# A change to a kernel

A Trainium2 kernel in Tile for eight cores. Each change is traced through the code before it is run; then its result is given, and at the end why.

## The inputs

From the reference program:

~~~python
kernel_name = 'mk_adaln_d1_jaxref_r4_884b7f'
~~~

The reference program's inputs, by name, type and shape, before any split over the cores:

~~~text
L0_attn_x: bfloat16 [2, 1024, 512]
L0_attn_Wq: bfloat16 [512, 2048]
L0_attn_Wk: bfloat16 [512, 512]
L0_attn_Wv: bfloat16 [512, 512]
L0_attn_Wo: bfloat16 [2048, 512]
L0_ffn_w_gate_up: bfloat16 [4096, 512]
L0_ffn_w_proj: bfloat16 [512, 2048]
L0_c: bfloat16 [2, 512]
L0_wmod: bfloat16 [512, 3072]
~~~

## The kernel

This version passes the check below.

~~~python
import ml_dtypes
import numpy as np
import concourse.bass as bass
import concourse.tile as tile
from concourse import mybir
BF = mybir.dt.bfloat16
F32 = mybir.dt.float32
AF = mybir.ActivationFunctionType
ALU = mybir.AluOpType
AX = mybir.AxisListType
EIGHT = ("core_a", "core_b", "hbm")
GROUPS = [list(range(8))]
S = 1024
def input_shard_spec():
    return {
        "L0_attn_x": (None, EIGHT, None),
        "L0_attn_Wq": (None, EIGHT),
        "L0_attn_Wk": (None, EIGHT),
        "L0_attn_Wv": (None, EIGHT),
        "L0_ffn_w_gate_up": (EIGHT, None),
        "L0_ffn_w_proj": (None, EIGHT),
        "L0_wmod": (None, EIGHT),
    }
def _tables():
    half = 32
    inv = 1.0 / 10000.0 ** (np.arange(half, dtype=np.float32) / half)
    ang = np.arange(S, dtype=np.float32)[:, None] * inv[None, :].astype(np.float32)
    cos = np.cos(ang).T
    sin = np.sin(ang).T
    c = np.tile(cos, (4, 1))
    s = np.concatenate([-sin, sin, -sin, sin], axis=0)
    ident = np.eye(128, dtype=np.float32)
    perm = ident[:, np.arange(128) ^ 32]
    cst = np.concatenate([ident, perm], axis=1)
    rope = np.concatenate([c, s], axis=1)
    return cst.astype(ml_dtypes.bfloat16), rope.astype(ml_dtypes.bfloat16)
class Steps:
    def __init__(self):
        self.now = 0
        self.due = []
    def later(self, delay, fn):
        self.due.append((self.now + delay, fn))
    def tick(self):
        self.now += 1
        run = [f for t, f in self.due if t <= self.now]
        self.due = [(t, f) for t, f in self.due if t > self.now]
        for f in run:
            f()
    def drain(self):
        while self.due:
            self.tick()
def kernel(tc, ins, outs):
    nc = tc.nc
    x, wq, wk, wv, wo = (ins["L0_attn_" + n] for n in ("x", "Wq", "Wk", "Wv", "Wo"))
    wgu, wpr, cin, wmod = (ins[n] for n in ("L0_ffn_w_gate_up", "L0_ffn_w_proj", "L0_c", "L0_wmod"))
    out = outs[0]
    cst_np, rope_np = _tables()
    cst_d = nc.inline_tensor(cst_np, name="cst_tab")
    rope_d = nc.inline_tensor(rope_np, name="rope_tab")
    V, A, G, T = nc.vector, nc.scalar, nc.gpsimd, nc.tensor
    SYNC = mybir.DependencyInfo(mybir.DependencyClass.Sync, mybir.DependencyReason.DATA)
    st = Steps()
    later = st.later
    with (
        tc.sbuf_pool(name="const", bufs=1) as cp,
        tc.sbuf_pool(name="work", bufs=2) as wp,
        tc.sbuf_pool(name="pw", bufs=4) as pw,
        tc.psum_pool(name="ps_o", bufs=2) as ps_o,
        tc.psum_pool(name="ps_g", bufs=2) as ps_g,
    ):
        s_cm = tc.psum_pool(name="ps_s", bufs=2)
        ps_s = s_cm.__enter__()
        def gbank(dt=F32, shape=(128, 512)):
            return ps_g.tile(list(shape), dt, name="g", tag="g")
        def ctile(shape, dt, name):
            return cp.tile(shape, dt, name=name)
        xs = [ctile([128, 512], BF, f"xs{b}") for b in range(2)]
        cst = ctile([128, 256], BF, "cst")
        c8 = ctile([8, 128], BF, "c8")
        wqkv = ctile([128, 4, 448], BF, "wqkv")
        rope = ctile([128, 2, S], BF, "rope")
        wo_sb = ctile([128, 16, 512], BF, "wo_sb")
        zmine = [ctile([128, 512], BF, f"zm{b}") for b in range(2)]
        zall = [ctile([128, 8, 512], BF, f"za{b}") for b in range(2)]
        mmine = ctile([128, 12], BF, "mmine")
        mall = ctile([128, 8, 12], BF, "mall")
        wg_a = ctile([128, 8, 4, 512], BF, "wg_a")
        wp_a = ctile([128, 8, 2, 512], BF, "wp_a")
        ot = [ctile([128, 8, 256], BF, f"ot{b}") for b in range(2)]
        at = [ctile([128, 8, 256], BF, f"at{b}") for b in range(2)]
        ones = ctile([128, 128], BF, "ones")
        neghalf = ctile([128, 1], F32, "neghalf")
        qT = [[ctile([128, 2, 512], BF, f"qT{b}{h}") for h in range(2)] for b in range(2)]
        kz = [[ctile([128, 2, 512], BF, f"kz{b}{h}") for h in range(2)] for b in range(2)]
        v1 = [[ctile([128, 4, 65], BF, f"v1{b}{h}") for h in range(2)] for b in range(2)]
        mod = ctile([128, 24, 2], F32, "mod")
        gbc = ctile([128, 2, 2, 512], BF, "gbc")
        wb = [ctile([128, 4, 448], BF, f"wb{b}") for b in range(2)]
        ident, perm = cst[:, 0:128], cst[:, 128:256]
        early_cm = tc.sbuf_pool(name="early", bufs=1)
        ep = early_cm.__enter__()
        wm = ep.tile([128, 4, 384], BF, name="wm")
        wg_in = ep.tile([128, 4, 512], BF, name="wg_in")
        wp_in = ep.tile([128, 4, 256], BF, name="wp_in")
        wg_m = ep.tile([128, 4, 512], BF, name="wg_m")
        wp_m = ep.tile([128, 2, 512], BF, name="wp_m")
        shared = [t[:] for t in (*zall, mall, wg_a, wp_a, *at)]
        with (
            tc.manual_schedule(),
            tc.collective(replica_groups=GROUPS, shared_outs=shared, sems=11) as cc,
        ):
            sem = iter(cc.sems)
            def exchange(dst, src, **pat):
                s_ = next(sem)
                inc = cc.remote_dma_broadcast_einops(dst, src, remote_sem=s_, **pat)
                return cc.wait_inc(s_, inc, acquire=[dst])
            nc.sync.dma_start(out=xs[0][:], in_=x[0])
            nc.scalar.dma_start(out=c8[:], in_=cin[:, :].rearrange("b (k p) -> (b k) p", p=128))
            nc.scalar.dma_start(out=cst[:, 0:128], in_=cst_d[:, 0:128])
            nc.sync.dma_start(out=wm[:], in_=wmod[:, :].rearrange("(k p) n -> p k n", p=128))
            nc.scalar.dma_start(out=wg_in[:], in_=wgu[:, :].rearrange("(t p) d -> p t d", p=128))
            nc.sync.dma_start(out=xs[1][:], in_=x[1])
            nc.sync.dma_start(out=wqkv[:, :, 0:256], in_=wq[:, :].rearrange("(k p) n -> p k n", p=128))
            nc.scalar.dma_start(out=wqkv[:, :, 256:320], in_=wk[:, :].rearrange("(k p) n -> p k n", p=128))
            nc.sync.dma_start(out=wqkv[:, :, 320:384], in_=wk[:, :].rearrange("(k p) n -> p k n", p=128))
            nc.scalar.dma_start(out=wqkv[:, :, 384:448], in_=wv[:, :].rearrange("(k p) n -> p k n", p=128))
            zero = ctile([128, 512], BF, "zero")
            V.memset(zero[:], 0.0)
            for b in range(2):
                for h in range(2):
                    V.memset(kz[b][h][64:128, 0, :], 0.0)
                    V.memset(kz[b][h][0:64, 1, :], 0.0)
            G.memset(neghalf[:], -0.5)
            G.memset(ones[:], 1.0)
            for b in range(2):
                for h in range(2):
                    G.memset(v1[b][h][:, :, 64:65], 1.0)
            def warm(n):
                w_ = ps_o.tile([128, 512], F32, name="warm", tag="o")
                for _ in range(n):
                    T.matmul(w_[:], lhsT=zero[:, 0:128], rhs=zero[:], start=True, stop=True)
            def rstd(var_ap, mul, eps, name):
                ve = wp.tile([128, 1], F32, name="ve_" + name, tag="ve")
                V.tensor_scalar(out=ve[:], in0=var_ap, scalar1=mul, scalar2=eps, op0=ALU.mult, op1=ALU.add)
                rs = wp.tile([128, 1], F32, name="rs_" + name, tag="rs")
                G.tensor_tensor(out=rs[:], in0=ve[:], in1=neghalf[:], op=ALU.pow)
                return rs
            def ln_stats(src, name):
                s6 = wp.tile([128, 6], F32, name="st_" + name, tag="st")
                V.bn_stats(out=s6[:], in_=src)
                mv = wp.tile([128, 2], F32, name="mv_" + name, tag="mv")
                V.bn_aggr(out=mv[:], in_=s6[:])
                return mv, rstd(mv[:, 1:2], 1.0, 1e-5, name)
            def ln_apply(src, dst, mv, rs):
                return V.tensor_scalar(out=dst, in0=src, scalar1=mv[:, 0:1], scalar2=rs[:], op0=ALU.subtract, op1=ALU.mult)
            def transpose4(src_chunks):
                pt = gbank(BF, (128, 4, 128))
                for i, s_ in enumerate(src_chunks):
                    T.transpose(pt[:, i, :], s_, ident)
                return pt
            v3 = lambda a: a.rearrange("p (g e) -> p g e", e=64)
            def quant(src, n, name):
                ng = n // 64
                sc = wp.tile([128, 4 * ng], F32, name="sc" + name, tag="sc")
                scb = ctile([128, 4 * ng], BF, "scb" + name)
                th = ctile([128, 4 * ng], F32, "th" + name)
                dst = ep.tile([128, 4, n], BF, name="q" + name)
                ab = [ep.tile([128, n], BF, name="ab" + name, tag="ab", bufs=4) for t in range(4)]
                sg = [ep.tile([128, n], BF, name="sg" + name, tag="sg", bufs=4) for t in range(4)]
                def red(t0, t1):
                    V.tensor_reduce(out=sc[:, t0 * ng:t1 * ng], in_=src[:, t0:t1, :].rearrange("p t (g e) -> p (t g) e", e=64),
                                    axis=AX.X, op=ALU.add, apply_absolute_value=True)
                def scales():
                    V.tensor_scalar(out=scb[:], in0=sc[:], scalar1=1.0 / 64.0, scalar2=1e-8, op0=ALU.mult, op1=ALU.max)
                    V.tensor_scalar(out=th[:], in0=scb[:], scalar1=0.501953125, scalar2=None, op0=ALU.mult)
                def act(t):
                    A.activation(ab[t][:], src[:, t, :], AF.Abs)
                    A.activation(sg[t][:], src[:, t, :], AF.Sign)
                def pool(t):
                    bc = lambda a: a[:, t * ng:(t + 1) * ng].unsqueeze(2).broadcast_to([128, ng, 64])
                    G.tensor_tensor(out=v3(sg[t][:]), in0=v3(sg[t][:]), in1=bc(scb[:]), op=ALU.mult)
                    G.tensor_tensor(out=v3(ab[t][:]), in0=v3(ab[t][:]), in1=bc(th[:]), op=ALU.subtract)
                def fin(t):
                    V.scalar_tensor_tensor(out=dst[:, t, :], in0=ab[t][:], scalar=0.0, in1=sg[t][:], op0=ALU.is_gt, op1=ALU.mult)
                return red, scales, act, pool, fin, dst
            g_red, g_scales, g_act, g_pool, g_fin, qg = quant(wg_in, 512, "g")
            def flip(q_, c, dst):
                pt = transpose4([q_[:, t, c * 128:(c + 1) * 128] for t in range(4)])
                later(1, lambda: A.copy(dst[:, c, :], pt[:].rearrange("p a b -> p (a b)")))
            zt = [wp.tile([128, 512], BF, name=f"z{b}", tag="z") for b in range(2)]
            warm(8)
            m0 = ln_stats(xs[0][:], "a0")
            ln_apply(xs[0][:], zt[0][:], *m0)
            cps = ps_o.tile([128, 8], BF, name="cps", tag="o")
            T.transpose(cps[:], c8[:], ident[0:8, 0:8])
            pt = transpose4([zt[0][:, i * 128:(i + 1) * 128] for i in range(4)])
            ct = ctile([128, 8], BF, "ct")
            V.tensor_copy(ct[:], cps[:])
            cth = ctile([128, 8], F32, "cth")
            A.activation(cth[:], ct[:], AF.Tanh, scale=0.5)
            V.tensor_copy(zmine[0][:], pt[:].rearrange("p a b -> p (a b)"))
            exchange(zall[0][:], zmine[0][:], repeat="R p f -> S p R f")
            cs1 = ctile([128, 8], F32, "cs1")
            V.scalar_tensor_tensor(out=cs1[:], in0=cth[:], scalar=1.0, in1=ct[:], op0=ALU.add, op1=ALU.mult)
            csil = ctile([128, 2, 4], BF, "csil")
            V.tensor_scalar(out=csil[:].rearrange("p b k -> p (b k)"), in0=cs1[:], scalar1=0.5, scalar2=None, op0=ALU.mult)
            mps = ps_o.tile([128, 3, 2], F32, name="mps", tag="o")
            for i in range(3):
                for k in range(4):
                    T.matmul(mps[:, i, :], lhsT=wm[:, k, i * 128:(i + 1) * 128], rhs=csil[:, :, k], start=(k == 0), stop=(k == 3))
            mflat = mps[:].rearrange("p a b -> p (a b)")
            V.tensor_copy(mmine[:, 0:6], mflat)
            m_done = V.tensor_tensor(out=mmine[:, 6:12], in0=mflat, in1=mmine[:, 0:6], op=ALU.subtract)
            exchange(mall[:], mmine[:], repeat="R p f -> S p R f")
            m1 = ln_stats(xs[1][:], "a1")
            warm(15)
            g_red(0, 2)
            ln_apply(xs[1][:], zt[1][:], *m1)
            g_red(2, 4)
            pt1 = transpose4([zt[1][:, i * 128:(i + 1) * 128] for i in range(4)])
            for t in range(3):
                g_act(t)
            A.copy(zmine[1][:], pt1[:].rearrange("p a b -> p (a b)"))
            warm(5)
            def after(dma, inst):
                tc.add_manual_dep(dma.ins, inst.ins.name, SYNC, reason="keep the DMA engines free for the exchange")
            after(nc.sync.dma_start(out=cst[:, 128:256], in_=cst_d[:, 128:256]), m_done)
            after(nc.sync.dma_start(out=rope[:], in_=rope_d[:, :].rearrange("p (t s) -> p t s", t=2)), m_done)
            after(nc.sync.dma_start(out=wp_in[:], in_=wpr[:, :].rearrange("(t p) h -> p t h", p=128)), m_done)
            exchange(zall[1][:], zmine[1][:], repeat="R p f -> S p R f")
            V.tensor_tensor(out=mod[:].rearrange("p (r i) b -> p r (i b)", i=3), in0=mall[:, :, 0:6], in1=mall[:, :, 6:12], op=ALU.add)
            sab = ctile([128, 4, 2], BF, "sab")
            V.tensor_copy(sab[:], mod[:, 0:4, :])
            cap = ctile([128, 4, 2], F32, "cap")
            V.tensor_scalar(out=cap[:], in0=mod[:, 4:8, :], scalar1=1.0, scalar2=None, op0=ALU.add)
            def scale_w(b):
                for k in range(4):
                    if k % 2:
                        A.activation(wb[b][:, k, :], wqkv[:, k, :], AF.Copy, scale=cap[:, k, b:b + 1])
                    else:
                        V.tensor_scalar(out=wb[b][:, k, :], in0=wqkv[:, k, :], scalar1=cap[:, k, b:b + 1], scalar2=None, op0=ALU.mult)
            scale_w(0)
            g_scales()
            g_act(3)
            for t in range(4):
                g_pool(t)
            bps = ps_o.tile([128, 3, 2], F32, name="bps", tag="o")
            for m in range(3):
                for k in range(4):
                    T.matmul(bps[:, m, :], lhsT=wqkv[:, k, m * 128:(m + 1) * 128], rhs=sab[:, k, :], start=(k == 0), stop=(k == 3))
            qb = ctile([128, 3, 2], F32, "qb")
            V.tensor_copy(qb[:], bps[:])
            bvp = ps_o.tile([1, 2, 64], F32, name="bvp", tag="o")
            for b in range(2):
                for k in range(4):
                    T.matmul(bvp[:, b, :], lhsT=sab[:, k, b:b + 1], rhs=wqkv[:, k, 384:448], start=(k == 0), stop=(k == 3))
            bv = ctile([1, 2, 64], BF, "bv")
            V.tensor_copy(bv[:], bvp[:])
            cbp = ctile([128, 4, 2], F32, "cbp")
            gate = ctile([128, 2, 4, 2], F32, "gate")
            def gates():
                V.tensor_scalar(out=cbp[:], in0=mod[:, 16:20, :], scalar1=1.0, scalar2=None, op0=ALU.add)
                for gi, base in ((0, 8), (1, 20)):
                    src = mod[:, base:base + 4, :]
                    gs = wp.tile([128, 4, 2], F32, name=f"gs{gi}", tag="gs")
                    V.tensor_scalar(out=gs[:], in0=src, scalar1=0.0, scalar2=2.0, op0=ALU.is_ge, op1=ALU.mult)
                    ng_ = wp.tile([128, 4, 2], F32, name=f"gn{gi}", tag="gn")
                    V.tensor_scalar(out=ng_[:], in0=src, scalar1=-1.0, scalar2=None, op0=ALU.mult)
                    ga_ = wp.tile([128, 4, 2], F32, name=f"gab{gi}", tag="gab")
                    V.tensor_tensor(out=ga_[:], in0=ng_[:], in1=src, op=ALU.max)
                    V.tensor_scalar(out=ga_[:], in0=ga_[:], scalar1=0.25, scalar2=0.5 if gi else 1.0, op0=ALU.max, op1=ALU.mult)
                    V.scalar_tensor_tensor(out=gate[:, gi, :, :], in0=gs[:], scalar=-1.0, in1=ga_[:], op0=ALU.add, op1=ALU.mult)
            def gate_rows(b, gi):
                dg = wp.tile([128, 4, 128], BF, name="dg", tag="dg")
                for k in range(4):
                    V.tensor_scalar(out=dg[:, k, :], in0=ident, scalar1=gate[:, gi, k, b:b + 1], scalar2=None, op0=ALU.mult)
                def mm():
                    gp = gbank()
                    T.matmul(gp[:], lhsT=ones[:], rhs=dg[:].rearrange("p a b -> p (a b)"), start=True, stop=True)
                    later(1, lambda: A.copy(gbc[:, b, gi, :], gp[:]))
                later(1, mm)
            def qkv_atoms(b, half, on_act):
                za = zall[b]
                r0 = half * 4
                ts = slice(half * 512, half * 512 + 512)
                def qk(m):
                    pp = gbank()
                    for k in range(4):
                        T.matmul(pp[:], lhsT=wb[b][:, k, m * 128:(m + 1) * 128], rhs=za[:, r0:r0 + 4, k * 128:(k + 1) * 128],
                                 start=(k == 0), stop=(k == 3))
                    qs = wp.tile([128, 512], BF, name="qs", tag="qs")
                    t1 = wp.tile([128, 512], BF, name="t1", tag="t1")
                    t2 = wp.tile([128, 512], BF, name="t2", tag="t2")
                    def evac():
                        if on_act:
                            A.activation(qs[:], pp[:], AF.Identity, bias=qb[:, m, b:b + 1])
                        else:
                            V.tensor_scalar(out=qs[:], in0=pp[:], scalar1=qb[:, m, b:b + 1], scalar2=None, op0=ALU.add)
                        later(1, rot)
                    def rot():
                        pr = gbank()
                        T.matmul(pr[:], lhsT=perm, rhs=qs[:], start=True, stop=True)
                        G.tensor_tensor(out=t1[:], in0=qs[:], in1=rope[:, 0, ts], op=ALU.mult)
                        V.tensor_tensor(out=t2[:], in0=pr[:], in1=rope[:, 1, ts], op=ALU.mult)
                        if m < 2:
                            V.tensor_tensor(out=qT[b][half][:, m, :], in0=t1[:], in1=t2[:], op=ALU.add)
                        else:
                            for hf in range(2):
                                ps = slice(64 * hf, 64 * hf + 64)
                                V.tensor_tensor(out=kz[b][half][ps, hf, :], in0=t1[ps, :], in1=t2[ps, :], op=ALU.add)
                    later(1, evac)
                def vv():
                    vp = gbank(F32, (128, 4, 64))
                    for j in range(4):
                        for k in range(4):
                            T.matmul(vp[:, j, :], lhsT=za[:, r0 + j, k * 128:(k + 1) * 128], rhs=wb[b][:, k, 384:448], start=(k == 0), stop=False)
                        T.matmul(vp[:, j, :], lhsT=ones[0:1, :], rhs=bv[:, b, :], start=False, stop=True)
                    later(1, lambda: V.tensor_copy(v1[b][half][:, :, 0:64], vp[:]))
                nop = lambda: None
                return [lambda: qk(2), nop, lambda: qk(0), nop, lambda: qk(1), nop, vv]
            t12 = ctile([128, 2, 512], BF, "t12")
            t22 = [ctile([128, 512], BF, f"t22{h}") for h in range(2)]
            def qkv_all(b):
                za = zall[b]
                def proj(m):
                    pp = ps_s.tile([128, 2, 512], F32, name="pp", tag="s")
                    for k in range(4):
                        for hf in range(2):
                            T.matmul(pp[:, hf, :], lhsT=wb[b][:, k, m * 128:(m + 1) * 128],
                                     rhs=za[:, 4 * hf:4 * hf + 4, k * 128:(k + 1) * 128], start=(k == 0), stop=(k == 3))
                    qs = wp.tile([128, 2, 512], BF, name="qs2", tag="qs2")
                    A.activation(qs[:], pp[:], AF.Identity, bias=qb[:, m, b:b + 1])
                    return qs
                def rot(m, qs):
                    for half in range(2):
                        pr = gbank()
                        T.matmul(pr[:], lhsT=perm, rhs=qs[:, half, :], start=True, stop=True)
                        t1, t2 = t12[:, half, :], t22[half]
                        ts = slice(half * 512, half * 512 + 512)
                        A.copy(t2[:], pr[:])
                        V.tensor_tensor(out=t1, in0=qs[:, half, :], in1=rope[:, 0, ts], op=ALU.mult)
                        V.tensor_tensor(out=t2[:], in0=t2[:], in1=rope[:, 1, ts], op=ALU.mult)
                        if m < 2:
                            V.tensor_tensor(out=qT[b][half][:, m, :], in0=t1, in1=t2[:], op=ALU.add)
                        else:
                            for hf in range(2):
                                ps = slice(64 * hf, 64 * hf + 64)
                                V.tensor_tensor(out=kz[b][half][ps, hf, :], in0=t1[ps], in1=t2[ps, :], op=ALU.add)
                def vv(half):
                    vp = ps_o.tile([128, 4, 64], F32, name="vp", tag="o")
                    for j in range(4):
                        for k in range(4):
                            T.matmul(vp[:, j, :], lhsT=za[:, half * 4 + j, k * 128:(k + 1) * 128], rhs=wb[b][:, k, 384:448], start=(k == 0), stop=False)
                        T.matmul(vp[:, j, :], lhsT=ones[0:1, :], rhs=bv[:, b, :], start=False, stop=True)
                    A.copy(v1[b][half][:, :, 0:64], vp[:])
                s2 = proj(2)
                s0 = proj(0)
                rot(2, s2)
                g_fin(0)
                g_fin(1)
                s1 = proj(1)
                rot(0, s0)
                g_fin(2)
                vv(0)
                rot(1, s1)
                vv(1)
                g_fin(3)
            fst = [{} for _ in range(2)]
            def wo_atoms(b):
                F = fst[b]
                def mm(j0):
                    if j0 == 0:
                        F["wop"] = gbank()
                    for j in range(j0, j0 + 4):
                        T.matmul(F["wop"][:], lhsT=at[b][:, j // 2, (j % 2) * 128:(j % 2) * 128 + 128], rhs=wo_sb[:, j, :],
                                 start=(j == 0), stop=(j == 15))
                    if j0 == 12:
                        later(1, ln2)
                def ln2():
                    x1 = F["x1"] = lp.tile([128, 512], F32, name=f"x1{b}")
                    V.tensor_tensor(out=x1[:], in0=F["wop"][:], in1=gbc[:, b, 0, :], op=ALU.mult)
                    V.tensor_tensor(out=x1[:], in0=x1[:], in1=xs[b][:], op=ALU.add)
                    mv, rs = ln_stats(x1[:], f"f{b}")
                    def fin():
                        z2 = wp.tile([128, 512], BF, name="z2", tag="z")
                        ln_apply(x1[:], z2[:], mv, rs)
                        later(1, lambda: tr(z2))
                    later(1, fin)
                def tr(z2):
                    pt = transpose4([z2[:, i * 128:(i + 1) * 128] for i in range(4)])
                    h2 = F["h2"] = lp.tile([128, 4, 128], BF, name=f"h2{b}")
                    def ev():
                        for k in range(4):
                            V.tensor_scalar(out=h2[:, k, :], in0=pt[:, k, :], scalar1=cbp[:, k, b:b + 1],
                                            scalar2=mod[:, 12 + k, b:b + 1], op0=ALU.mult, op1=ALU.add)
                    later(1, ev)
                return [lambda j=j: mm(j) for j in (0, 4, 8, 12)]
            def gu_atoms(b, wide, sq_eng):
                F = fst[b]
                def half(pg, hc, i0):
                    for i in (i0, i0 + 1):
                        r, o_ = (hc + i) // 4, ((hc + i) % 4) * 128
                        for k in range(4):
                            T.matmul(pg[:, i, :], lhsT=wg_a[:, r, k, o_:o_ + 128], rhs=F["h2"][:, k, :], start=(k == 0), stop=(k == 3))
                def gate_done():
                    pg = F["pg"]
                    th = wp.tile([128, 4, 128], BF, name="th", tag="th")
                    u = F["u"] = wp.tile([128, 4, 128], BF, name="u", tag="u")
                    def a1():
                        A.activation(th[:], pg, AF.Tanh, scale=0.5)
                        later(1, lambda: V.scalar_tensor_tensor(out=u[:], in0=th[:], scalar=1.0, in1=pg, op0=ALU.add, op1=ALU.mult))
                    later(0 if wide else 1, a1)
                def up_done(j):
                    pu, u = F["pu"], F["u"]
                    if j == 0:
                        F["hh"] = lp.tile([128, 16, 128], BF, name=f"hh{b}", tag="hh")
                        F["sq"] = lp.tile([128, 16, 128], BF, name=f"sq{b}", tag="sq")
                    hh, sq = F["hh"], F["sq"]
                    js = slice(4 * j, 4 * j + 4)
                    def a1():
                        V.tensor_tensor(out=hh[:, js, :], in0=u[:], in1=pu, op=ALU.mult)
                        if sq_eng is A:
                            A.activation(sq[:, js, :], hh[:, js, :], AF.Square)
                        else:
                            G.tensor_tensor(out=sq[:, js, :], in0=hh[:, js, :], in1=hh[:, js, :], op=ALU.mult)
                    later(1, a1)
                def atom(j, w):
                    if w % 2 == 0:
                        t_ = wide.tile([128, 4, 128], F32, name="gu", tag="t") if wide else gbank(F32, (128, 4, 128))
                        F["pg" if w == 0 else "pu"] = t_[:]
                    if w < 2:
                        half(F["pg"], 4 * j, 2 * w)
                        if w == 1:
                            gate_done()
                    else:
                        half(F["pu"], 16 + 4 * j, 2 * (w - 2))
                        if w == 3:
                            up_done(j)
                return [lambda j=j, w=w: atom(j, w) for j in range(4) for w in range(4)]
            def zhalf(b, c):
                return zall[b][:].rearrange("p r f -> p (r f)").rearrange("p (c r f) -> p c r f", c=2, r=8)[:, c]
            def proj_atoms(b):
                F = fst[b]
                def mm(c, j0):
                    cs_ = slice(256 * c, 256 * c + 256)
                    if j0 == 0:
                        F["yp", c] = gbank(F32, (128, 256))
                    for j in range(j0, j0 + 8):
                        T.matmul(F["yp", c][:], lhsT=F["hh"][:, j, :], rhs=wp_a[:, j // 2, j % 2, cs_], start=(j == 0), stop=(j == 15))
                    if j0 == 8:
                        later(2, lambda: fin(c))
                def ss():
                    sp_ = ps_o.tile([128, 1], F32, name="sp", tag="o")
                    for j in range(16):
                        T.matmul(sp_[:], lhsT=F["sq"][:, j, :], rhs=ones[:, 0:1], start=(j == 0), stop=(j == 15))
                    def r():
                        F["rr"] = rstd(sp_[:], 1.0 / 8192.0, float(np.finfo(np.float32).eps), f"r{b}")
                    later(1, r)
                def fin(c):
                    cs_ = slice(256 * c, 256 * c + 256)
                    y1 = wp.tile([128, 256], F32, name="y1", tag="y1")
                    V.scalar_tensor_tensor(out=y1[:], in0=F["yp", c][:], scalar=F["rr"][:], in1=gbc[:, b, 1, cs_], op0=ALU.mult, op1=ALU.mult)
                    y = wp.tile([128, 256], BF, name="y", tag="y")
                    V.tensor_tensor(out=y[:], in0=y1[:], in1=F["x1"][:, cs_], op=ALU.add)
                    dst = (zhalf(b, 0), zhalf(0, 1) if b else at[0][:])[c]
                    exchange(dst, y[:], repeat="R p f -> S p R f")
                    nc.sync.dma_start(out=out[b].rearrange("(r p) f -> p r f", p=128)[:, :, cs_], in_=dst)
                return [lambda c=c, j=j: mm(c, j) for c in range(2) for j in (0, 8)], ss
            groups = []
            for b in range(2):
                for qi in range(8):
                    for g0 in range(0, qi + 1, 2):
                        groups.append((b, qi, g0, min(2, qi + 1 - g0)))
            stile, ptile, otile = {}, {}, {}
            def emit_s(i):
                b, qi, g0, n = groups[i]
                s_ = stile[i] = ps_s.tile([128, 2, 2, 2, 128], F32, name="s", tag="s")
                for kk in range(n):
                    kb = g0 + kk
                    ks = slice(kb % 4 * 128, kb % 4 * 128 + 128)
                    q_ = slice(qi % 4 * 128, qi % 4 * 128 + 128)
                    for hf in range(2):
                        T.matmul(s_[:, kk, hf, :, :], lhsT=kz[b][kb // 4][:, hf, ks], rhs=qT[b][qi // 4][:, :, q_], start=True, stop=True)
            def emit_exp(i):
                n = groups[i][3]
                p_ = ptile[i] = pw.tile([128, 2, 2, 2, 128], BF, name="p", tag="p")
                A.activation(p_[:, 0:n], stile.pop(i)[:, 0:n], AF.Exp, scale=0.125)
            def emit_mask(i):
                b, qi, g0, n = groups[i]
                if g0 + n == qi + 1:
                    pd = ptile[i][:, n - 1].rearrange("p a b c -> p (a b) c")
                    G.affine_select(out=pd, in_=pd, pattern=[[0, 4], [1, 128]], base=0, channel_multiplier=-1,
                                    compare_op=ALU.is_ge, fill=0.0)
            def emit_pv(i):
                b, qi, g0, n = groups[i]
                if g0 == 0:
                    otile[b, qi] = ps_o.tile([128, 4, 65], F32, name="o", tag="o")
                o, p_ = otile[b, qi], ptile.pop(i)
                for kk in range(n):
                    kb = g0 + kk
                    for h in range(4):
                        T.matmul(o[:, h, :], lhsT=p_[:, kk, h % 2, h // 2, :], rhs=v1[b][kb // 4][:, kb % 4, :],
                                 start=(kb == 0 and h == 0), stop=(kb == qi), skip_group_check=True)
                if g0 + n == qi + 1:
                    later(1, lambda: normalize(b, qi))
            def normalize(b, qi):
                o = otile.pop((b, qi))
                rc = wp.tile([128, 4], F32, name="rc", tag="rc")
                V.reciprocal(out=rc[:], in_=o[:, :, 64])
                on = wp.tile([128, 4, 64], BF, name="on", tag="on")
                V.tensor_tensor(out=on[:], in0=o[:, :, 0:64], in1=rc[:].unsqueeze(2).broadcast_to([128, 4, 64]), op=ALU.mult)
                def tr():
                    op = ps_o.tile([128, 2, 128], BF, name="op", tag="o")
                    for c in range(2):
                        T.transpose(op[:, c, :], on[:, 2 * c:2 * c + 2, :].rearrange("p a b -> p (a b)"), ident)
                    def ev():
                        V.tensor_copy(ot[b][:, qi, :], op[:].rearrange("p a b -> p (a b)"))
                        if qi == 7:
                            exchange(at[b][:], ot[b][:], rearrange="R p S f -> S p R f")
                    later(1, ev)
                later(1, tr)
            def run(atoms):
                for a in atoms:
                    st.tick()
                    a()
            qkv_all(0)
            p_red, p_scales, p_act, p_pool, p_fin, qp = quant(wp_in, 256, "p")
            def send_g():
                exchange(wg_a[:], wg_m[:], repeat="R p c h -> S p R c h")
            def send_p():
                exchange(wp_a[:], wp_m[:], repeat="R p c h -> S p R c h")
            def p_start():
                p_red(0, 4)
                p_scales()
            def p_two(t):
                p_act(t)
                p_pool(t)
            for h in range(4):
                nc.sync.dma_start(out=wo_sb[:, 4 * h:4 * h + 4, :], in_=wo[512 * h:512 * (h + 1), :].rearrange("(j p) n -> p j n", p=128))
            nb = len(groups) // 2
            seq0 = [[] for _ in range(nb)]
            seq1 = [[] for _ in range(nb)]
            def put(seq, at_, atoms, every=1):
                for k, a in enumerate(atoms):
                    seq[min(nb - 1, at_ + k // every)].append(a)
            put(seq0, 0, [lambda c=c: flip(qg, c, wg_m) for c in range(4)] + [lambda: None, send_g])
            put(seq0, 1, [lambda: scale_w(1)])
            put(seq0, 3, qkv_atoms(1, 0, False))
            put(seq0, 8, [p_start] + [lambda t=t: p_two(t) for t in range(4)])
            put(seq0, 13, [lambda t=t: p_fin(t) for t in range(4)], 2)
            put(seq0, 16, [lambda c=c: flip(qp, c, wp_m) for c in range(2)] + [lambda: None, send_p])
            put(seq0, 13, qkv_atoms(1, 1, False))
            put(seq1, 0, [gates] + [lambda b=b, gi=gi: gate_rows(b, gi) for gi in range(2) for b in range(2)])
            emit_s(0)
            late = None
            for i in range(nb):
                if i + 1 < nb:
                    emit_s(i + 1)
                emit_exp(i)
                st.tick()
                emit_mask(i)
                if i > 1:
                    emit_pv(i - 2)
                for a in seq0[i]:
                    a()
            emit_pv(nb - 2)
            emit_pv(nb - 1)
            st.drain()
            early_cm.__exit__(None, None, None)
            late_cm = tc.sbuf_pool(name="late", bufs=1, reuse_waits="tile")
            lp = late_cm.__enter__()
            gu0 = gu_atoms(0, None, G)
            put(seq1, 5, wo_atoms(0))
            put(seq1, 12, gu0[:8])
            emit_s(nb)
            for i in range(nb, 2 * nb):
                if i + 1 < 2 * nb:
                    emit_s(i + 1)
                emit_exp(i)
                st.tick()
                emit_mask(i)
                if i > nb + 1:
                    emit_pv(i - 2)
                for a in seq1[i - nb]:
                    a()
            emit_pv(2 * nb - 2)
            emit_pv(2 * nb - 1)
            run(gu0[8:])
            s_cm.__exit__(None, None, None)
            t_cm = tc.psum_pool(name="ps_t", bufs=4, reuse_waits="tile")
            ps_t = t_cm.__enter__()
            p0, ss0 = proj_atoms(0)
            run(wo_atoms(1))
            run([lambda: (ss0(), p0[0](), p0[1]()), lambda: (p0[2](), p0[3]())])
            st.drain()
            run(gu_atoms(1, ps_t, A))
            p1, ss1 = proj_atoms(1)
            st.drain()
            run([lambda: (p1[0](), p1[2](), p1[1](), ss1(), p1[3]())])
            st.drain()
            t_cm.__exit__(None, None, None)
            late_cm.__exit__(None, None, None)
~~~

## The check

Each version is built for the chip and then run in the instruction-level simulator with its race detector on. The run must end, and the outputs must be finite and agree with the reference within bounds. A version can fail by a data race, a semaphore race, a deadlock, NaN or inf, wrong values, a read of memory that it has not written, or a refusal by the build. The simulator fills memory that was never written with NaN and refuses most reads of bytes that still belong to an earlier tile. Tile gives a tile its slot at its first write; tiles of one tag take their slots in the order in which the code first writes them, while other ready work may be reordered; a deadlock over slots is found when the kernel is built. The race detector takes semaphore waits and drains, with what follows from them, as order. Queue order serves between TensorE's matmuls and transposes, except in the row-tile case below; on another engine it does not order a compute instruction's write after an earlier compute instruction's read, whatever the distance. It also counts as data races, when nothing orders them, two engines on one PSUM bank and 32-partition quadrant, reads included; two matmuls from different row tiles of one tiling mode into one bank and quadrant; and two Pool instructions in which different Q7 cores both read or both write the same 16 partitions, the cores being counted from each operand's start partition. A wait on an engine's compute instruction covers its earlier compute instructions. Most reads of SBUF or PSUM bytes last written under another tensor's name are refused, padding included.

## Change 1, to the kernel above

~~~diff
--- before.py
+++ after.py
@@ -135,6 +135,10 @@
             for b in range(2):
                 for h in range(2):
                     G.memset(v1[b][h][:, :, 64:65], 1.0)
+            sel = ctile([128, 2], BF, "sel")
+            G.memset(sel[:], 0.0)
+            G.memset(sel[0:64, 0:1], 1.0)
+            G.memset(sel[64:128, 1:2], 1.0)
             def warm(n):
                 w_ = ps_o.tile([128, 512], F32, name="warm", tag="o")
                 for _ in range(n):
@@ -279,6 +283,81 @@
                     T.matmul(gp[:], lhsT=ones[:], rhs=dg[:].rearrange("p a b -> p (a b)"), start=True, stop=True)
                     later(1, lambda: A.copy(gbc[:, b, gi, :], gp[:]))
                 later(1, mm)
+            nm = [ctile([128, 6], BF, f"nm{b}") for b in range(2)]
+            qk_scale = [ctile([128, 1], F32, f"qks{b}") for b in range(2)]
+            bad = [ctile([1, 1], mybir.dt.int32, f"bad{b}") for b in range(2)]
+            def norm_mm(b, m, half, sq):
+                nps = gbank(F32, (128, 4, 2))
+                for j in range(4):
+                    T.matmul(nps[:, j, :], lhsT=sq[:, j * 128:(j + 1) * 128], rhs=sel[:], start=True, stop=True)
+                return lambda: V.tensor_reduce(out=nm[b][:, 2 * m + half:2 * m + half + 1], in_=nps[:].rearrange("p a b -> p (a b)"),
+                                               axis=AX.X, op=ALU.max)
+            def norm_atoms(b):
+                F = {}
+                def a0():
+                    n2 = wp.tile([128, 2], BF, name="n2", tag="n2")
+                    V.tensor_reduce(out=n2[:, 0:1], in_=nm[b][:, 0:4], axis=AX.X, op=ALU.max)
+                    V.tensor_reduce(out=n2[:, 1:2], in_=nm[b][:, 4:6], axis=AX.X, op=ALU.max)
+                    F["n2"] = n2
+                def a1():
+                    tp = gbank(BF, (1, 2, 128))
+                    for i in range(2):
+                        T.transpose(tp[:, i, :], F["n2"][:, i:i + 1], ident)
+                    F["tp"] = tp
+                def a2():
+                    m2 = wp.tile([1, 2], F32, name="m2", tag="m2")
+                    V.tensor_reduce(out=m2[:], in_=F["tp"][:], axis=AX.X, op=ALU.max)
+                    pr = wp.tile([1, 1], F32, name="npr", tag="npr")
+                    V.tensor_tensor(out=pr[:], in0=m2[:, 0:1], in1=m2[:, 1:2], op=ALU.mult)
+                    sc = wp.tile([1, 1], BF, name="nsc", tag="nsc")
+                    V.tensor_scalar(out=sc[:], in0=pr[:], scalar1=64.0 * 3600.0, scalar2=0.125, op0=ALU.is_le, op1=ALU.mult)
+                    V.tensor_scalar(out=bad[b][:], in0=sc[:], scalar1=0.0, scalar2=None, op0=ALU.is_equal)
+                    F["sc"] = sc
+                def a3():
+                    bp = gbank(F32, (128, 1))
+                    T.matmul(bp[:], lhsT=ones[0:1, :], rhs=F["sc"][:], start=True, stop=True)
+                    F["bp"] = bp
+                return [a0, a1, a2, a3, lambda: V.tensor_copy(qk_scale[b][:], F["bp"][:])]
+            def exact_attention(b):
+                sf = zall[0][:].rearrange("p r f -> p (r f)").bitcast(F32)[:, 0:1024]
+                pf = zall[0][:].rearrange("p r f -> p (r f)")[:, 2048:3072]
+                ptf = zall[0][:].rearrange("p r f -> p (r f)")[:, 3072:4096]
+                for qi in range(8):
+                    n = (qi + 1) * 128
+                    on = wp.tile([128, 4, 64], BF, name="onx", tag="on")
+                    for h in range(4):
+                        hf, m = h % 2, h // 2
+                        ps = slice(64 * hf, 64 * hf + 64)
+                        s_ = ps_s.tile([128, 1024], F32, name="sx", tag="s")
+                        for c in range(0, n, 512):
+                            w = min(512, n - c)
+                            T.matmul(s_[:, c:c + w], lhsT=qT[b][qi // 4][ps, m, qi % 4 * 128:qi % 4 * 128 + 128],
+                                     rhs=kz[b][c // 512][ps, hf, 0:w], start=True, stop=True)
+                        A.activation(sf[:, 0:n], s_[:, 0:n], AF.Copy, scale=0.125)
+                        G.affine_select(out=sf[:, n - 128:n], in_=sf[:, n - 128:n], pattern=[[-1, 128]], base=0, channel_multiplier=1,
+                                        compare_op=ALU.is_ge, fill=-3.0e38)
+                        mx = wp.tile([128, 1], F32, name="mx", tag="mx")
+                        V.tensor_reduce(out=mx[:], in_=sf[:, 0:n], axis=AX.X, op=ALU.max)
+                        V.tensor_scalar(out=sf[:, 0:n], in0=sf[:, 0:n], scalar1=mx[:], scalar2=-100.0, op0=ALU.subtract, op1=ALU.max)
+                        A.activation(pf[:, 0:n], sf[:, 0:n], AF.Exp)
+                        pt = gbank(BF, (128, 8, 128))
+                        for kb in range(qi + 1):
+                            T.transpose(pt[:, kb, :], pf[:, kb * 128:(kb + 1) * 128], ident)
+                        V.tensor_copy(ptf[:, 0:n], pt[:].rearrange("p a b -> p (a b)")[:, 0:n])
+                        o = ps_o.tile([128, 65], F32, name="ox", tag="o")
+                        for kb in range(qi + 1):
+                            T.matmul(o[:], lhsT=ptf[:, kb * 128:(kb + 1) * 128], rhs=v1[b][kb // 4][:, kb % 4, :], start=(kb == 0), stop=(kb == qi))
+                        rc = wp.tile([128, 1], F32, name="rcx", tag="rcx")
+                        V.reciprocal(out=rc[:], in_=o[:, 64:65])
+                        V.tensor_scalar(out=on[:, h, :], in0=o[:, 0:64], scalar1=rc[:], scalar2=None, op0=ALU.mult)
+                    op = ps_o.tile([128, 2, 128], BF, name="opx", tag="o")
+                    for c in range(2):
+                        T.transpose(op[:, c, :], on[:, 2 * c:2 * c + 2, :].rearrange("p a b -> p (a b)"), ident)
+                    V.tensor_copy(ot[b][:, qi, :], op[:].rearrange("p a b -> p (a b)"))
+            def guard(b):
+                flag = nc.values_load(bad[b][0:1, 0:1], min_val=0, max_val=1)
+                with tc.If(flag != 0, preferred_fallthrough_block=False):
+                    exact_attention(b)
             def qkv_atoms(b, half, on_act):
                 za = zall[b]
                 r0 = half * 4
@@ -291,12 +370,15 @@
                     qs = wp.tile([128, 512], BF, name="qs", tag="qs")
                     t1 = wp.tile([128, 512], BF, name="t1", tag="t1")
                     t2 = wp.tile([128, 512], BF, name="t2", tag="t2")
+                    nsq = wp.tile([128, 512], BF, name="nsq", tag="nsq")
                     def evac():
                         if on_act:
                             A.activation(qs[:], pp[:], AF.Identity, bias=qb[:, m, b:b + 1])
                         else:
                             V.tensor_scalar(out=qs[:], in0=pp[:], scalar1=qb[:, m, b:b + 1], scalar2=None, op0=ALU.add)
+                        G.tensor_tensor(out=nsq[:], in0=qs[:], in1=qs[:], op=ALU.mult)
                         later(1, rot)
+                        later(2, lambda: later(1, norm_mm(b, m, half, nsq)))
                     def rot():
                         pr = gbank()
                         T.matmul(pr[:], lhsT=perm, rhs=qs[:], start=True, stop=True)
@@ -331,6 +413,11 @@
                     qs = wp.tile([128, 2, 512], BF, name="qs2", tag="qs2")
                     A.activation(qs[:], pp[:], AF.Identity, bias=qb[:, m, b:b + 1])
                     return qs
+                def norms(m, qs):
+                    for half in range(2):
+                        nsq = wp.tile([128, 512], BF, name="nsq", tag="nsq")
+                        V.tensor_tensor(out=nsq[:], in0=qs[:, half, :], in1=qs[:, half, :], op=ALU.mult)
+                        norm_mm(b, m, half, nsq)()
                 def rot(m, qs):
                     for half in range(2):
                         pr = gbank()
@@ -356,15 +443,17 @@
                 s2 = proj(2)
                 s0 = proj(0)
                 rot(2, s2)
-                g_fin(0)
-                g_fin(1)
+                norms(2, s2)
                 s1 = proj(1)
                 rot(0, s0)
-                g_fin(2)
+                norms(0, s0)
+                g_fin(0)
                 vv(0)
                 rot(1, s1)
+                norms(1, s1)
                 vv(1)
-                g_fin(3)
+                for t in range(1, 4):
+                    g_fin(t)
             fst = [{} for _ in range(2)]
             def wo_atoms(b):
                 F = fst[b]
@@ -484,7 +573,7 @@
             def emit_exp(i):
                 n = groups[i][3]
                 p_ = ptile[i] = pw.tile([128, 2, 2, 2, 128], BF, name="p", tag="p")
-                A.activation(p_[:, 0:n], stile.pop(i)[:, 0:n], AF.Exp, scale=0.125)
+                A.activation(p_[:, 0:n], stile.pop(i)[:, 0:n], AF.Exp, scale=qk_scale[groups[i][0]][:])
             def emit_mask(i):
                 b, qi, g0, n = groups[i]
                 if g0 + n == qi + 1:
@@ -516,6 +605,7 @@
                     def ev():
                         V.tensor_copy(ot[b][:, qi, :], op[:].rearrange("p a b -> p (a b)"))
                         if qi == 7:
+                            guard(b)
                             exchange(at[b][:], ot[b][:], rearrange="R p S f -> S p R f")
                     later(1, ev)
                 later(1, tr)
@@ -551,6 +641,8 @@
             put(seq0, 16, [lambda c=c: flip(qp, c, wp_m) for c in range(2)] + [lambda: None, send_p])
             put(seq0, 13, qkv_atoms(1, 1, False))
             put(seq1, 0, [gates] + [lambda b=b, gi=gi: gate_rows(b, gi) for gi in range(2) for b in range(2)])
+            for a in norm_atoms(0):
+                a()
             emit_s(0)
             late = None
             for i in range(nb):
@@ -572,6 +664,8 @@
             gu0 = gu_atoms(0, None, G)
             put(seq1, 5, wo_atoms(0))
             put(seq1, 12, gu0[:8])
+            for a in norm_atoms(1):
+                a()
             emit_s(nb)
             for i in range(nb, 2 * nb):
                 if i + 1 < 2 * nb:
~~~

### Trace

1. Hunks in order.
 - `sel`, a bf16 [128, 2] const, gets three Pool memsets.
 - New consts are `nm`, `qk_scale` and `bad`. New functions are `norm_mm`, `norm_atoms`, `exact_attention` and `guard`. They touch tags `g`, `s`, `o`, `on` and the new work tags `n2`, `m2`, `npr`, `nsc`, `mx`, `rcx`.
 - `qk` gains `nsq` (tag `nsq`), a Pool square and a delayed `norm_mm`.
 - `qkv_all` gains `norms`, and the `g_fin` calls move.
 - `emit_exp` takes its scale from `qk_scale[b]`.
 - `ev` calls `guard(b)` before the `at` exchange.
 - `norm_atoms(0)` and `norm_atoms(1)` run before the first `emit_s` of each batch.

2. Who writes `sel` before it is read? `G.memset(sel[:], 0.0)` covers all of it, then the two halves receive 1.0. The halves start at partitions 0 and 64, legal starts, and Tile tracks the overlapping writes. All of `sel` is written before `norm_mm` reads it.

3. Space. Const per partition, padded to 32 bytes, sums to about 147360 B. The large parts are `wg_a` 32768, `wo_sb`, `wp_a` and the `zall` pair 16384 each, `ot`, `at`, `qT` and `kz` 8192 each, `wb` 7168, and `t12` plus `t22` 4096. Work is 2 × 11648 = 23296. `pw` is 8192. Early is 29696, since `ab` and `sg` share tags between the two `quant` calls. The old total is 208544.
 Added const: 32 + 64 + 64 + 64 = 224. Added work: 2 × (1024 + 6 × 32) = 2432; `onx` shares tag `on`. The new total is 211200 against about 208 KiB, the usable size the Trainium skill gives on its SBUF page. It fits by about 1600 B. The late pool is smaller than early.

4. Operands of `norm_mm`. `lhsT=sq[:, j*128:(j+1)*128]` is [128, 128] and `rhs=sel[:]` is [128, 2], so the output [128, 2] matches `nps[:, j, :]`. Four disjoint column pairs share one bank, each one matmul with start and stop, so a later clear of bits harms nothing. The reduce reads 8 fp32 and writes one bf16 column in SBUF. It is a max, so no sum is kept in low precision. Columns 2m+half for m = 0, 1, 2 and half = 0, 1 fill 0 to 5; every `nm` column is written before `a0` reads.

5. `norm_atoms`. `T.transpose(tp[:, i, :], F["n2"][:, i:i + 1], ident)` gives [1, 128] bf16 in even, word-aligned runs. The reduce yields [1, 2]. `sc` is 0.125 or 0, both exact in bf16, and `bad` is 1 exactly where `sc` is 0. The rank-1 matmul with `ones[0:1, :]` spreads it to [128, 1] in PSUM, and `qk_scale` is fp32 [128, 1], a pointer scale the ScalarE page allows. The normal scale is exactly 0.125, so probabilities do not change.

6. `qkv_all`. `qs2` has two slots: `s2`, `s0`, then `s1`. `norms(2, s2)` stands before `s1 = proj(1)`, so slot 0's last reader is emitted before its reuse. Each `nps` is reduced in line. The fourth `g_fin` still precedes the first flip. The `g` tag never holds more than two live tiles here.

7. `g` slots in seq0, two banks. A `qk` at trip i allocates `pp` after tick T = i+1, evacuates at T+1, rotates at T+2, runs `norm_mm` at T+3 and reduces at T+4.
 First: `qk(2)` at i=3, T=4, with `norm_mm` at tick 7; `pp` of i=5 is live until its evac later in that tick, so two are live.
 Middle: i=15, T=16, evac at 17. At i=17 (tick 18) `flip(qp, 1)` allocates a `pt` and `qk(1)` a `pp`. At tick 19 the due list holds `norm_mm` for i=15, queued at tick 17, ahead of the `A.copy` of `pt` and the evac of `pp`. So `nps` is written in code order while two tiles are still unread: three against `bufs=2`.
 Is it a cycle? The matmul into `nps` needs the `A.copy` of `pt` or the evac of `pp`. That copy needs only earlier transposes and the earlier `emit_exp(18)`, whose scores were emitted on TensorE before. The copy depends on nothing after `nps`. Ready work on the other engines may go ahead of the blocked first write, so the slot comes free. The order of first writes is kept. It is a stall, unless the builder under `manual_schedule` insists on strict code order across engines, which the printed lines do not show.
 Last: `vv` at i=19; at tick 21 `nps` joins `vp`, two live.

8. `nsq` has two slots. The matmul reading one is emitted at T+3, ahead of the next evac in that tick. No extra tile is held.

9. `guard(0)` runs at tick 23 in `st.drain()`. Normalize is at 21, `tr` at 22, and the last norm reduce at 22. No `g` or `s` tile is live.
 `guard(1)` runs at the third tick of `run(gu0[8:])`, before `s_cm` closes. There `pg` of j=2 is live in one `g` bank, and its tanh comes after the guard. `exact_attention` writes one `pt` at a time and copies it at once, so the other bank suffices when slots come from a free pool. `s` and `o` tiles are consumed inside.

10. Is the branch sound if taken? `sf` covers 2048 bf16 elements, `pf` and `ptf` 1024 each, exactly the 4096 of `zall[0]`, which is no longer needed by `qkv_all(0)`. For b=1, could another core's `fin` overwrite `zall[0]` early? Those sends follow `proj_atoms(0)` on TensorE, behind `wo_atoms(1)`, which needs `at[1]` from every core, and that exchange is emitted after `guard(1)`. Row tiles at 0 and 64 write different `s` slots in turn, with the evacuation between reuses.

11. Is `bad` written before `values_load`? `norm_atoms(b)` writes it long before `ev` at qi 7, and Tile places the wait. The threshold 64·3600 bounds the scaled score by 60, so the plain exp stays finite; beyond it the scale is 0 and the exact path replaces `ot`. How the builder treats `tc.If` within `manual_schedule` and `collective` is not shown.

12. Weighing. No missing writer, illegal operand or unordered access appears. The riskiest spot is `nps` at tick 19 with both `g` banks held; it is closed by `later(1, lambda: A.copy(dst[:, c, :], ...))`, which does not depend on `nps`. The next risk is the conditional block with a live `pg`. A pass is forecast, with a slot deadlock at build as the main alternative.

Verdict before the run: it passes the check (chance of passing: 62 in 100).

### Result

The version deadlocked.

~~~text
concourse.bass_interp.DeadlockException: Deadlock detected!
Tile g_2632 (needed by I-2620, BassTileConditionalBlock from kernel.py::359) is waiting for a slot of tag 'g' (without tag= or offset=, a tile's tag is its name) of pool 'ps_g' (bufs=2); only 1 of that tag's slots is held (by g_2583), but this control-flow block can't start until as many are free as its body uses.
If the tiles on a line above must be live at the same time, raise bufs= for their tag or give some of them another tag.
Core 0, ins I-3477, InstRemoteDMABroadcastHostgenTriggerAnt from kernel.py::115 deadlocked waiting for instruction I-2697, InstTensorCopy from kernel.py::356 to complete in instruction I-3477
Core 0, ins I-3477, InstRemoteDMABroadcastHostgenTriggerAnt from kernel.py::115 deadlocked waiting for instruction I-2782, InstTensorCopy from kernel.py::356 to complete in instruction I-3477
Core 0, ins I-3477, InstRemoteDMABroadcastHostgenTriggerAnt from kernel.py::115 deadlocked waiting for instruction
~~~

## Trying a fix

Step 9 named the spot, a live `pg` at `guard(1)`, but let the other bank suffice. The message refutes that: block I-2620 waits at g_2632, likely `pt` in `exact_attention`, until as many `g` slots are free as its body uses. g_2583, likely `pg`, holds one; its tanh follows the guard.

~~~diff
--- before.py
+++ after.py
@@ -341,5 +341,5 @@
                         V.tensor_scalar(out=sf[:, 0:n], in0=sf[:, 0:n], scalar1=mx[:], scalar2=-100.0, op0=ALU.subtract, op1=ALU.max)
                         A.activation(pf[:, 0:n], sf[:, 0:n], AF.Exp)
-                        pt = gbank(BF, (128, 8, 128))
+                        pt = ps_s.tile([128, 8, 128], BF, name="ptx", tag="s")
                         for kb in range(qi + 1):
                             T.transpose(pt[:, kb, :], pf[:, kb * 128:(kb + 1) * 128], ident)
~~~

The body no longer uses tag `g`, so a held `pg` cannot stop the block. All `s` tiles have been read by their exp before either guard, and `pt` takes 2 KiB of a 4 KiB slot, so PSUM stays at eight banks. Inside the arm `sx` is evacuated before `pt`. Hidden risks are the Pool memset of `sel` that starts at partition 64 and the conditional beside the exchanges; a pass remains more likely. Chance of passing: 70 in 100.

The patched version passed the check.

The pass confirms that without a `g` tile in the body of `exact_attention` the block can start while `pg` stays held; the patched version was not run on a chip. The patch cures the fault. Inside the arm, scores and transposes now share the two `s` slots. The output does not show whether the arm was ever taken, so the pass does not vouch for the values that the arm computes.

## Why change 1 failed

The deciding rule comes from the message: a control-flow block starts only when as many slots of a tag are free as its whole body uses for tiles that it first writes. A slot that the body takes and gives back in turn still counts in that demand. Here `pg` held one of the two `g` slots, its tanh is emitted after the block, and the block waited for both slots.

Before the change no conditional block stood between the writing of `pg` and its tanh. Each new `g` tile then waited for one slot only, and the readers that free a slot did not stand behind a block that waited for it.

On a chip. The build stops while the instructions are being ordered, so no program exists and nothing reaches a chip.

The trace in hindsight. Step 9 went wrong. It saw `pg` of j=2 live with its tanh after the guard, and then closed with "so the other bank suffices when slots come from a free pool". That assumes that slots are taken one by one inside the block. An `If` is scheduled as one unit, so its demand has to be met before it starts, and the inner `gbank` call repeats 32 times over two slots.

Step 12 ranked the block with a live `pg` second and named a slot deadlock as the alternative, but let step 9 stand.

Step 7's three `g` tiles at tick 19 remain in the patched version, which leaves those lines alone. Calling them a stall agrees with the pass.

To carry over. When a conditional block that allocates pool tiles is added where every engine keeps the written order, as under `manual_schedule()` here, compare the slots its whole body uses per tag for tiles that it first writes with the slots free at its start, counting as held every tile that is written before the block and has its last use in or after it.
